# A change to a kernel

A Trainium2 kernel in raw Bass. Each change is traced through the code before it is run; then its result is given, and at the end why.

## The inputs

From the reference program:

~~~python
kernel_name = 'mk_flamingo_gated_d2_seqx_r8_1de002'
~~~

The reference program's inputs, by name, type and shape:

~~~text
x: float32 [32, 64, 512]
ctx_4096: float32 [32, 64, 512]
g_xattn: float32 [2]
g_ffn: float32 [2]
L0_xattn_Wq: float32 [512, 64]
L0_xattn_Wk: float32 [512, 64]
L0_xattn_Wv: float32 [512, 64]
L0_xattn_Wo: float32 [64, 512]
L0_xattn_bo: float32 [64]
L0_xattn_g: float32 [1, 64, 1]
L0_ffn_W_res: float32 [16, 512]
L0_ffn_W_pre: float32 [4, 512]
L0_ffn_W_post: float32 [4, 512]
L0_ffn_H_res_base: float32 [4, 4]
L0_ffn_H_pre_base: float32 [4]
L0_ffn_H_post_base: float32 [4]
L0_ffn_gate: float32 [1]
L0_ffn_W_branch: float32 [128, 128]
L1_ffn_gate_w: float32 [16, 512]
L1_ffn_bias: float32 [16]
L1_ffn_Wg: float32 [16, 256, 512]
L1_ffn_Wu: float32 [16, 256, 512]
L1_ffn_Wd: float32 [16, 512, 256]
L1_ffn_Sg: float32 [256, 512]
L1_ffn_Su: float32 [256, 512]
L1_ffn_Sd: float32 [512, 256]
~~~

## The kernel

This version passes the check below. Parts that the changes do not touch are left out, as marked.

~~~python
from contextlib import ExitStack
import concourse.bass as bass
from concourse import mybir
class Count:
    def __init__(self, engine, semaphore):
        self.engine, self.semaphore = engine, semaphore
        self.value, self.index, self.per_turn = 0, 0, 0
    def loop(self, index, per_turn):
        self.index, self.per_turn, self.first = index, per_turn, self.value
    def done(self, turns):
        assert self.value == self.first + self.per_turn, (self.value - self.first, self.per_turn)
        self.value = self.first + turns * self.per_turn
        self.index, self.per_turn = 0, 0
    def mark(self, instruction):
        instruction.then_inc(self.semaphore, 1)
        self.value += 1
        return self.value
    def wait(self, mark=None):
        value = self.value if mark is None else mark
        self.engine.wait_ge(self.semaphore, self.index * self.per_turn + value if self.per_turn else value)
    def link(self, instruction):
        self.mark(instruction)
        self.wait()
def flamingo_program(nc, x, ctx_kv, wq, wk, wv, wo, bo, rms_gain, gates, w24, base24, sig_gate, w_branch,
                     gate_w, bias, wgu, wd, consts, out, stop=None):
    f32, f32r, i32 = mybir.dt.float32, mybir.dt.float32r, mybir.dt.int32
    ALU, ACT, AX = mybir.AluOpType, mybir.ActivationFunctionType, mybir.AxisListType.X
    ROWS, N = x.shape
    P = 128
    T = ROWS // P
    C = 64
    HD = wq.shape[1]
    HC = HD // P
    NC = N // P
    HEADS = 8
    D = HD // HEADS
    SCALE = D ** -0.5
    DH1 = 8
    G1 = C // DH1
    S = 4
# ... lines 41 to 50 left out
    with ctx:
        def sb(name, shape, dt=f32):
            return ctx.enter_context(nc.sbuf_tensor(name, shape, dt))
        def sem(name):
            return ctx.enter_context(nc.semaphore(name))
        x_all = sb("x_all", [P, T, N])
# ... lines 57 to 63 left out
        ident, kv_mask, batch_of = cst[:, 0:P], cst[:, P:2 * P], cst[:, 2 * P:2 * P + 2]
        gts = sb("gts", [P, 4])
        tanh_g = sb("tanh_g", [P, 4])
        bo_sb = sb("bo_sb", [P, 1])
        rg_sb = sb("rg_sb", [P, 1])
        gain0 = sb("gain0", [P, 1])
        w24_sb = sb("w24_sb", [P, NC, 24])
        b24_sb = sb("b24_sb", [P, 24])
        sg_sb = sb("sg_sb", [P, 1])
        sgt = sb("sgt", [P, 4])
        wb_sb = sb("wb_sb", [P, P])
        gw_sb = sb("gw_sb", [P, NC, E])
        gwh = sb("gwh", [P, NC, E], f32r)
        gwl = sb("gwl", [P, NC, E], f32r)
        bias_sb = sb("bias_sb", [P, E])
# ... lines 79 to 85 stand in the diff
        dve_own = sem("dve_own")
        o_stored = sem("o_stored")
        s_tanh = sem("s_tanh")
        s_mt = sem("s_mt")
        s_mtc = sem("s_mtc")
        sctx_ready = sem("sctx_ready")
# ... lines 92 to 94 left out
        ek_ready = sem("ek_ready")
        tk_done = sem("tk_done")
        evk = sem("evk")
        qp_done = sem("qp_done")
        qsub_done = sem("qsub_done")
        eq_ready = sem("eq_ready")
        rq_ready = sem("rq_ready")
        p_ready = sem("p_ready")
        tq_done = sem("tq_done")
        evq = sem("evq")
        ctx_high = sem("ctx_high")
        y_high = sem("y_high")
        y32_ready = sem("y32_ready")
        g_done = sem("g_done")
        gsb_done = sem("gsb_done")
# ... lines 110 to 115 stand in the diff
        nm1_ready = sem("nm1_ready")
        e1_ready = sem("e1_ready")
        ct_done = sem("ct_done")
        ct_copied = sem("ct_copied")
        e1t_done = sem("e1t_done")
        e1t_copied = sem("e1t_copied")
        kv_done = sem("kv_done")
        kv_copied = sem("kv_copied")
# ... lines 124 to 129 left out
        def at(tensor, t, *rest):
            alone = isinstance(t, int) and len(tensor.shape) > 2
            return tensor[(slice(None), t if alone else bass.ds(t, 1), *rest)]
        def rsqrt(own, v, y, a, b):
            own.link(nc.vector.tensor_scalar(y.bitcast(i32), v.bitcast(i32), 1, None, ALU.logical_shift_right))
            own.link(nc.vector.tensor_scalar(y.bitcast(i32), y.bitcast(i32), -1.0, 1597463007.0, ALU.mult, ALU.add))
            for _ in range(4):
                own.link(nc.vector.tensor_tensor(a, y, y, ALU.mult))
                own.link(nc.vector.tensor_tensor(b, a, v, ALU.mult))
                own.link(nc.vector.tensor_scalar(a, b, -0.5, 1.5, ALU.mult, ALU.add))
                own.link(nc.vector.tensor_tensor(y, y, a, ALU.mult))
        def ln_rstd(own, t0=0, t1=T):
            v, p, q = ln_tmp[:, 0, t0:t1], ln_tmp[:, 1, t0:t1], ln_tmp[:, 1, T + t0:T + t1]
            own.link(nc.vector.tensor_scalar(v, mv[:, t0:t1, 1], LN_EPS, None, ALU.add))
            rsqrt(own, v, rstd[:, t0:t1], p, q)
        O = ExitStack()
        o_all = O.enter_context(nc.sbuf_tensor("o_all", [P, T, N], f32))
        ss = O.enter_context(nc.sbuf_tensor("ss", [P, T, 2 * NC], f32))
        own = Count(nc.vector, dve_own)
        A = ExitStack()
        with A:
            def sa(name, shape, dt=f32):
                return A.enter_context(nc.sbuf_tensor(name, shape, dt))
            ct = sa("ct", [P, 2, N])
            wq32 = sa("wq32", [P, HD])
            wk32 = sa("wk32", [P, HD])
            wqh, wql = sa("wqh", [P, HD], f32r), sa("wql", [P, HD], f32r)
            wkh, wkl = sa("wkh", [P, HD], f32r), sa("wkl", [P, HD], f32r)
            wv_sb = sa("wv_sb", [P, HC, C])
            wo_sb = sa("wo_sb", [P, HC, C])
            mt = sa("mt", [P, HEADS, C])
            y32 = sa("y32", [P, N])
            sctx = sa("sctx", [P, 2, N], f32r)
            sy = sa("sy", [P, 2, N], f32r)
            ctxT = sa("ctxT", [P, 2, NC, P])
            e1 = sa("e1", [P, N])
            e1T = sa("e1T", [P, NC, P])
            nm1 = sa("nm1", [P, 1])
            s1 = sa("s1", [P, 2])
            nmax = sa("nmax", [P, 8])
            sk = sa("sk", [P, 8])
            rsk = sa("rsk", [P, 4])
            ek = sa("ek", [P, 2, N])
            ekT = sa("ekT", [P, 4, NC, P])
            mx = sa("mx", [P, 2, HEADS])
            qs = sa("qs", [P, 2, HD])
            eq = sa("eq", [P, 4, HD])
            sumq = sa("sumq", [P, 4, HEADS])
            rq = sa("rq", [P, 4, HEADS])
            pq_sb = sa("pq_sb", [P, 4, HD])
            pT = sa("pT", [P, 8, HC, P])
# ... lines 181 to 186 stand in the diff
            def tiles(engine, tile, own=None, per_pair=0):
                tile(0, 0)
                tile(1, 1)
                with engine.Fori(1, T // 2 - 1) as u:
                    if own:
                        own.loop(u - 1, per_pair)
# ... lines 193 to 198 left out
            def real(t, s, behind):
                return not isinstance(t, int) or 0 <= 8 * t + s - behind < 8 * T
            with nc.Block() as block:
                @block.sync
                def _(sp):
                    for dst, src in ((cst, consts), (wk32, wk), (wq32, wq), (bo_sb, bo), (rg_sb, rms_gain), (gts, gates),
                                     (b24_sb, base24), (sg_sb, sig_gate), (wb_sb, w_branch), (bias_sb, bias)):
# ... lines 206 to 220 left out
                        refill(2 * u, 0)
                        refill(2 * u + 1, 1)
                NW = 14 * 16
                @block.tensor
                def _(pe):
                    pe.wait_ge(dma_w, NW)
# ... lines 227 to 241 stand in the diff
                    def prep2(t, parity):
                        pe.wait_ge(ct_copied, t + 1)
                        pe.wait_ge(e1_ready, t + 1)
                        for i in range(NC):
                            last = nc.tensor.transpose(pm[:, i * P:(i + 1) * P], e1[:, i * P:(i + 1) * P], ident)
                        last.then_inc(e1t_done, 1)
                    def prep3(t, parity):
                        pe.wait_ge(e1t_copied, t + 1)
                        for i in range(NC):
                            last = nc.tensor.matmul(pm[:, 0:P], e1T[:, i, :], ctxT[:, parity, i, :],
                                                    start=(i == 0), stop=(i == NC - 1))
                        last.then_inc(kv_done, 1)
                    def tile(t, parity):
# ... lines 255 to 267 stand in the diff
                                nc.tensor.matmul(pq[s % 2][:, :], sy[:, b, c * P:(c + 1) * P], wqh[:, :],
                                                 start=True, stop=False)
                                nc.tensor.matmul(pq[s % 2][:, :], sy[:, b, c * P:(c + 1) * P], wql[:, :],
                                                 start=False, stop=True).then_inc(qp_done, 1)
                                pe.wait_ge(sctx_ready, j + 1)
                                at_least(pe, ek_ready, g)
                                nc.tensor.matmul(pk[:, :], wkh[:, c * P:(c + 1) * P], sctx[:, b, :],
# ... lines 275 to 311 stand in the diff
                                                            ctxT[:, tp, i, C * bb:C * bb + C],
# ... lines 313 to 325 stand in the diff
                    prep2(0, 0)
                    prep3(0, 0)
                    tiles(nc.tensor, tile)
                @block.scalar
                def _(act):
                    act.wait_ge(dma_w, NW)
# ... lines 332 to 338 stand in the diff
                        if not isinstance(t, int) or t > 0:
                            at_least(act, g_done, 8 * t - 8)
                        nc.scalar.activation(ctxT[:, parity, :, :], pm[:, :].rearrange("p (i c) -> p i c", c=P),
                                             ACT.Copy).then_inc(ct_copied, 1)
                        act.wait_ge(nm1_ready, t + 1)
                        at_least(act, e1t_done, t)
                        nc.scalar.activation(e1[:, :], ct[:, parity, :], ACT.Exp, bias=nm1[:, :],
                                             accum_out=s1[:, 0:1]).then_inc(e1_ready, 1)
                    def prep2(t, parity):
                        act.wait_ge(e1t_done, t + 1)
                        at_least(act, kv_done, t)
                        nc.scalar.activation(e1T[:, :, :], pm[:, :].rearrange("p (i c) -> p i c", c=P),
                                             ACT.Copy).then_inc(e1t_copied, 1)
                    def high(source, parts, b, ready):
                        r = slice(C * b, C * b + C)
                        nc.scalar.activation(parts[r, b, :], source[r, :], ACT.Copy).then_inc(ready, 1)
                    def high_parts(t, parity, b):
                        at_least(act, kp_done, 8 * t + 4 * b - 4)
                        high(ct[:, parity, :], sctx, b, ctx_high)
                        act.wait_ge(y32_ready, t + 1)
                        at_least(act, qp_done, 8 * t + 4 * b - 4)
                        high(y32, sy, b, y_high)
                    def tile(t, parity):
# ... lines 362 to 404 stand in the diff
                    prep2(0, 0)
                    tiles(nc.scalar, tile)
                @block.gpsimd
# ... lines 408 to 418 stand in the diff
                                                        ALU.mult).then_inc(p_ready, 1)
                    tiles(nc.gpsimd, tile)
                @block.vector
                def _(dve):
                    dve.wait_ge(dma_w, NW)
                    for w, hi, lo in ((wk32, wkh, wkl), (wq32, wqh, wql)):
                        own.link(nc.vector.tensor_copy(hi[:, :], w[:, :]))
                        own.mark(nc.vector.tensor_tensor(lo[:, :], w[:, :], hi[:, :].bitcast(f32), ALU.subtract))
                    own.link(nc.vector.tensor_copy(gwh[:, :, :], gw_sb[:, :, :]))
                    own.mark(nc.vector.tensor_tensor(gwl[:, :, :], gw_sb[:, :, :], gwh[:, :, :].bitcast(f32), ALU.subtract))
                    dve.wait_ge(s_tanh, 1)
                    own.link(nc.vector.tensor_scalar(gain0[:, :], rg_sb[:, :], tanh_g[:, 0:1], float(C) ** 0.5,
# ... lines 431 to 438 left out
                    def low(source, parts, b, ready):
                        r, q = slice(C * b, C * b + C), slice(C * (1 - b), C * (1 - b) + C)
                        nc.vector.tensor_tensor(parts[q, b, :], source[r, :], parts[r, b, :].bitcast(f32),
                                                ALU.subtract).then_inc(ready, 1)
# ... lines 443 to 448 left out
                    def prep(t, parity):
                        dve.wait_ge(ctx_loaded[parity], 16 * (t // 2 + 1) if isinstance(t, int) else 8 * (t - parity) + 16)
                        at_least(dve, e1_ready, t)
                        nc.vector.tensor_reduce(nm1[:, :], ct[:, parity, :], AX, ALU.max, negate=True).then_inc(nm1_ready, 1)
                        at_least(dve, sy_ready, 2 * t)
                        nc.vector.tensor_scalar(y32[:, :], at(x_all, t), at(mv, t, slice(0, 1)), at(rstd, t),
                                                ALU.subtract, ALU.mult).then_inc(y32_ready, 1)
                    def prep_kv(t):
                        dve.wait_ge(kv_done, t + 1)
                        dve.wait_ge(e1_ready, t + 1)
                        own.link(nc.vector.reciprocal(s1[:, 1:2], s1[:, 0:1]))
                        nc.vector.scalar_tensor_tensor(out=at(kv1_all, t), in0=pm[:, 0:P], scalar=s1[:, 1:2], in1=kv_mask,
                                                       op0=ALU.mult, op1=ALU.mult).then_inc(kv_copied, 1)
                    def tile(t, parity):
                        for s in range(8):
                            b, c = s // 4, s % 4
                            g, j = 8 * t + s, 2 * t + b
                            k = (s - 1) % 4
                            if real(t, s, 0):
                                dve.wait_ge(kp_done, g + 1)
                                nc.vector.tensor_reduce(nmax[:, s:s + 1], pk[:, :], AX, ALU.max,
                                                        negate=True).then_inc(kmax_ready, 1)
# ... lines 471 to 492 stand in the diff
                                at_least(dve, o_done, 4 * j - 8)
                                for half in range(2):
# ... lines 495 to 522 stand in the diff
                            if isinstance(t, int) and t == 0 and s == 6:
                                ln_rstd(own, 4, T)
                    prep(0, 0)
                    low_ctx(0, 0, 0)
                    low_y(0, 0)
                    prep_kv(0)
                    tiles(nc.vector, tile, own, 42)
        def at_least(engine, semaphore, value):
            if not isinstance(value, int) or value > 0:
                engine.wait_ge(semaphore, value)
        def turns(engine, n, body, own=None, per_turn=0):
# ... lines 534 to 540 left out
        def row_stats(own, t, place):
            nc.vector.sem_inc(waits_over)
            own.link(nc.vector.bn_stats(stats[:, place, :], at(x_all, t)))
            nc.vector.sem_inc(waits_over)
            own.link(nc.vector.bn_aggr(moments[:, place, :], stats[:, place, :]))
            own.mark(nc.vector.tensor_scalar(at(mv, t), moments[:, place, :], 1.0, None, ALU.mult))
        def dump(where):
            if stop == where:
                with nc.Block() as block2:
                    @block2.sync
                    def _(sp):
                        if where == "A":
                            sp.dma_start(out.rearrange("(t p) n -> p t n", p=P), o_all[:, :, :]).then_inc(out_stored, 16)
# ... lines 554 to 566 left out
        r_all = O.enter_context(nc.sbuf_tensor("r_all", [P, T, 2 * NC], f32))
        rt = O.enter_context(nc.sbuf_tensor("rt", [P, 2, 2 * NC, C], f32))
        scaled = O.enter_context(nc.sbuf_tensor("scaled", [P, 2, N], f32))
# ... lines 570 to 573 left out
        with nc.Block() as block:
            @block.scalar
            def _(act):
                act.wait_ge(norm_ready, 1)
                def step(t, parity, reuse):
                    if reuse:
                        act.wait_ge(spread, t - 1)
                    nc.scalar.activation(rt[:, parity, :, :],
                                         r_all[:, t if isinstance(t, int) else bass.ds(t, 1), :].rearrange(
                                             "p a k -> p (a k)" if not isinstance(t, int) else "p k -> p k")
                                         .unsqueeze(2).broadcast_to([P, 2 * NC, C]), ACT.Copy).then_inc(rt_ready, 1)
# ... lines 585 to 590 left out
            def _(pe):
                def step(t, parity, reuse):
# ... lines 593 to 595 left out
                    for i in range(NC):
                        last = nc.tensor.matmul(psum[parity][:, i * P:(i + 1) * P],
                                                rt[:, parity, 2 * i:2 * i + 2, :].rearrange("p b c -> p (b c)"),
                                                ident, start=True, stop=True)
# ... lines 600 to 606 left out
            def _(dve):
                flat, rflat = ss[:, :, :].rearrange("p t k -> p (t k)"), r_all[:, :, :].rearrange("p t k -> p (t k)")
# ... lines 609 to 611 left out
                def pair(u):
                    for parity in range(2):
                        t = 2 * u + parity
                        dve.wait_ge(spread, t + 1)
                        nc.vector.tensor_tensor(scaled[:, parity, :], at(o_all, t), psum[parity][:, :],
                                                ALU.mult).then_inc(x_normed, 1)
                        dve.wait_ge(x_normed, t + 1)
                        own.link(nc.vector.scalar_tensor_tensor(out=at(x_all, t), in0=scaled[:, parity, :],
                                                                scalar=gain0[:, :], in1=at(x_all, t),
                                                                op0=ALU.mult, op1=ALU.add))
                        row_stats(own, t, parity)
                turns(nc.vector, T // 2, pair, own, 8)
                own.wait()
# ... lines 625 to 637 left out
        with ExitStack() as R:
            y4 = R.enter_context(nc.sbuf_tensor("y4", [P, GROUP, N], f32))
            yT = R.enter_context(nc.sbuf_tensor("yT", [P, GROUP, NC, P], f32))
            y_ready, y_turned, yT_ready, lg_done, lg_copied = (
                sem(n) for n in ("y_ready", "y_turned", "yT_ready", "lg_done", "lg_copied"))
            with nc.Block() as block:
                @block.vector
                def _(dve):
                    def group(u):
                        at_least(dve, y_turned, GROUP * u)
                        for i in range(GROUP):
                            t = GROUP * u + i
                            nc.vector.tensor_scalar(y4[:, i, :], at(x_all, t), at(mv, t, slice(0, 1)), at(rstd, t),
                                                    ALU.subtract, ALU.mult).then_inc(y_ready, 1)
# ... lines 652 to 655 left out
                    own.link(nc.vector.tensor_scalar(v, ms, RMS_EPS, None, ALU.add))
# ... lines 657 to 663 left out
                def _(pe):
                    def group(u):
# ... lines 666 to 672 left out
                        def logits(i):
# ... lines 674 to 683 left out
                def _(act):
                    def group(u):
                        def copy(i):
# ... lines 687 to 689 left out
                            nc.scalar.activation(yT[:, i, :, :].rearrange("p c n -> p (c n)"), psum[i][:, :],
                                                 ACT.Copy).then_inc(yT_ready, 1)
                        def logits(i):
                            at_least(act, lg_done, GROUP * u + i + 1)
                            nc.scalar.activation(at(lg, GROUP * u + i), psum[4 + i][:, 0:24],
                                                 ACT.Copy).then_inc(lg_copied, 1)
# ... lines 696 to 700 left out
        with ExitStack() as R:
            def rb(name, shape):
                return R.enter_context(nc.sbuf_tensor(name, shape, f32))
# ... lines 704 to 721 left out
            with nc.Block() as block:
# ... lines 723 to 743 left out
                def _(dve):
                    V = nc.vector
                    def ask(instruction, wait=True):
                        instruction.then_inc(to_act, 1)
                        calls.value += 1
                        if wait:
                            calls.wait()
# ... lines 751 to 761 left out
                    with V.Fori(0, (ITERS - 1) // BLOCK) as k:
# ... lines 763 to 774 left out
                        ask(V.tensor_copy(cb[:, 0:1], csum[:, 0:1]), wait=False)
# ... lines 776 to 801 left out
        with ExitStack() as R:
# ... lines 803 to 806 left out
            with nc.Block() as block:
                @block.tensor
                def _(pe):
                    with nc.tensor.Fori(0, T // 2) as u:
                        for i in range(2):
                            t = 2 * u + i
                            at_least(pe, xp_ready, t + 1)
                            nc.tensor.transpose(psum[i][:, 0:P], xp[:, i, :], ident).then_inc(xp_turned, 1)
# ... lines 815 to 818 left out
                def _(act):
                    with nc.scalar.Fori(0, T // 2) as u:
                        for i in range(2):
                            at_least(act, xp_turned, 2 * u + i + 1)
                            nc.scalar.activation(xpT[:, i, :], psum[i][:, 0:P], ACT.Copy).then_inc(xpT_ready, 1)
                @block.vector
                def _(dve):
                    V = nc.vector
                    with V.Fori(0, T // 2) as u:
                        own.loop(u, 2 * (1 + S - 1 + S * S + S + 3))
                        for i in range(2):
# ... lines 830 to 847 left out
                            for j in range(S):
                                for k in range(S):
                                    if j:
                                        own.wait(marks[k])
# ... lines 852 to 855 left out
                            for k in range(S):
                                own.wait(marks[k])
# ... lines 858 to 860 left out
                            own.wait()
                            row_stats(own, t, i)
                        own.done(T // 2)
                    own.wait()
# ... lines 865 to 868 left out
        with ExitStack() as R:
            def rc(name, shape):
                return R.enter_context(nc.sbuf_tensor(name, shape, f32))
# ... lines 872 to 881 left out
            with nc.Block() as block:
# ... lines 883 to 909 left out
                def _(act):
                    def group(u):
                        b = GROUP * u
                        def exps(i):
# ... lines 914 to 916 left out
                            nc.scalar.activation(e4[:, i, :], q4[:, i, :], ACT.Exp).then_inc(exp_rdy, 1)
                        def copy(i):
# ... lines 919 to 921 left out
                            nc.scalar.activation(qT[:, i, :], psum[2 + i % 2][:, :], ACT.Copy).then_inc(qT_rdy, 1)
# ... lines 923 to 925 left out
                def _(pool):
                    def group(u):
                        b = GROUP * u
                        def probs(i):
# ... lines 930 to 932 left out
                            nc.gpsimd.tensor_copy(kvf[:, i, :], at(kv1_all, b + i)).then_inc(kvf_rdy, 1)
# ... lines 934 to 941 left out
                def _(dve):
                    V = nc.vector
                    def group(u):
                        b = GROUP * u
                        def norm(i):
                            if i == 0:
                                at_least(dve, y_trn, b)
                            V.tensor_scalar(y4[:, i, :], at(x_all, b + i), at(mv, b + i, slice(0, 1)), at(rstd, b + i),
                                            ALU.subtract, ALU.mult).then_inc(y_rdy, 1)
                        def shift(i):
# ... lines 952 to 955 left out
                            V.tensor_tensor(grouped(q4[:, i, :]), grouped(psum[i % 2][:, :]), spread_g(mx4[:, i, :]),
                                            ALU.subtract).then_inc(sub_rdy, 1)
                        def sums_(i):
# ... lines 959 to 962 left out
                            V.reciprocal(rc4[:, i, :], su4[:, i, :]).then_inc(rcp_rdy, 1)
                        def update(i):
                            at_least(dve, o_rdy, b + i + 1)
                            V.scalar_tensor_tensor(out=at(x_all, b + i), in0=psum[4 + i % 2][:, :],
                                                   scalar=tanh_g[:, 1:2], in1=at(x_all, b + i),
                                                   op0=ALU.mult, op1=ALU.add).then_inc(x_rdy, 1)
# ... lines 969 to 972 left out
                    own.wait()
# ... lines 974 to 979 left out
        with ExitStack() as R:
            def rd(name, shape):
                return R.enter_context(nc.sbuf_tensor(name, shape, f32))
# ... lines 983 to 991 left out
            with nc.Block() as block:
                @block.vector
                def _(dve):
                    V = nc.vector
                    def group(u):
                        b = GROUP * u
                        def norm(i):
                            if i == 0:
                                at_least(dve, y_trn, b)
                            V.tensor_scalar(y4[:, i, :], at(x_all, b + i), at(mv, b + i, slice(0, 1)), at(rstd, b + i),
                                            ALU.subtract, ALU.mult).then_inc(y_rdy, 1)
                        def low(i):
                            at_least(dve, hi_rdy, b + i + 1)
                            cols = bass.ds((b + i) * P, P)
                            V.tensor_tensor(xl[:, :, cols], psum[i][:, :].rearrange("p (c n) -> p c n", n=P),
                                            xh[:, :, cols].bitcast(f32), ALU.subtract).then_inc(lo_rdy, 1)
                        staggered(((norm, 0), (low, 1)))
                        at_least(dve, sco_rdy, u + 1)
                        V.tensor_copy(sc[:, bass.ds(b, GROUP), :],
                                      psum[5][:, 0:GROUP * E].rearrange("p (t e) -> p t e", e=E)).then_inc(sco_cp, 1)
# ... lines 1012 to 1025 left out
                    own.wait()
# ... lines 1027 to 1030 left out
                    own.wait()
# ... lines 1032 to 1041 left out
                def _(act):
                    def group(u):
                        b = GROUP * u
                        for i in range(GROUP):
                            at_least(act, y_trn, b + i + 1)
                            nc.scalar.activation(xh[:, :, bass.ds((b + i) * P, P)],
                                                 psum[i][:, :].rearrange("p (c n) -> p c n", n=P),
                                                 ACT.Copy).then_inc(hi_rdy, 1)
                        at_least(act, gate_rdy, u + 1)
                        nc.scalar.activation(s16[:, :], psum[4][0:E, :], ACT.Copy).then_inc(gate_cp, 1)
# ... lines 1052 to 1054 left out
                    nc.scalar.activation(flat_sc, flat_sc, ACT.Exp, scale=-1.0).then_inc(exp_ans, 1)
# ... lines 1056 to 1083 left out
        with ExitStack() as R:
# ... lines 1085 to 1105 left out
            with nc.Block() as block:
# ... lines 1107 to 1123 left out
                def _(pool):
                    def split(n, parity):
# ... lines 1126 to 1130 left out
                        nc.gpsimd.tensor_tensor(wl[parity][:, :], w32[:, :], wh[parity][:, :].bitcast(f32),
                                                ALU.subtract).then_inc(w_split, 1)
# ... lines 1133 to 1179 left out
                def _(act):
                    def expert(n, parity, carry):
                        for tb in range(TB):
                            for ic in range(IC):
# ... lines 1184 to 1186 left out
                                nc.scalar.activation(sg2[:, ic, :], psum[2 * ic][:, :], ACT.Silu).then_inc(silu_done, 1)
                    all_experts(nc.scalar, expert)
                @block.vector
                def _(dve):
                    V = nc.vector
                    def hidden(n, tb, ic):
# ... lines 1193 to 1199 left out
                        V.tensor_tensor(zl[:, tb % 2, ic, :], z32[:, ic, :], zh[:, tb % 2, ic, :].bitcast(f32),
                                        ALU.subtract).then_inc(z_ready, 1)
                    def add(n, tb):
                        for tt in range(4):
                            t = 4 * tb + tt
                            dve.wait_ge(down_done, 4 * (TB * n + tb) + tt + 1)
                            V.scalar_tensor_tensor(out=x_all[:, t, :], in0=psum[4 + tt][:, :],
                                                   scalar=at(cw, n, slice(t, t + 1)), in1=x_all[:, t, :],
                                                   op0=ALU.mult, op1=ALU.add).then_inc(acc_done, 1)
# ... lines 1209 to 1218 left out
def kernel(x, ctx_4096, g_xattn, g_ffn, L0_xattn_Wq, L0_xattn_Wk, L0_xattn_Wv, L0_xattn_Wo, L0_xattn_bo, L0_xattn_g,
# ... lines 1220 to 1231 left out
    B, C, N = x.shape
    H = L1_ffn_Sg.shape[1]
    I = L1_ffn_Sg.shape[0]
    E = L1_ffn_Wg.shape[0]
    P = 128
# ... lines 1237 to 1274 left out
~~~

## The check

Each version is built for the chip and then run in the instruction-level simulator with its race detector on. The run must end, and the outputs must be finite and agree with the reference within bounds. A version can fail by a data race, a semaphore race, a deadlock, NaN or inf, wrong values, a read of memory that it has not written, or a refusal by the build. The simulator fills memory that was never written with NaN and refuses most reads of bytes that still belong to an earlier tile.

## Change 1, to the kernel above

~~~diff
--- before.py
+++ after.py
@@ -79,7 +79,7 @@
         lg = sb("lg", [P, T, 24])
         cw = sb("cw", [P, E + 1, T])
         psum = [ctx.enter_context(nc.psum_tensor(f"bank{i}", [P, 512], f32)) for i in range(8)]
-        pk, pq, trk, trq, pg, po, pm = psum[0], psum[1:3], *psum[3:8]
+        pk, pq, tr, pg, po, pm = psum[0], psum[1:3], psum[3], psum[4], psum[5:7], psum[7]
         dma_w = sem("dma_w")
         dma_x = [sem(f"dma_x{i}") for i in range(4)]
         ctx_loaded = [sem(f"ctx_loaded{i}") for i in range(2)]
@@ -110,6 +110,10 @@
         a_done = sem("a_done")
         at_done = sem("at_done")
         o_done = sem("o_done")
+        ot_ready = sem("ot_ready")
+        o_turned = sem("o_turned")
+        half_summed = sem("half_summed")
+        quarters_ready = sem("quarters_ready")
         sq_ready = sem("sq_ready")
         ssq_done = sem("ssq_done")
         ss_copied = sem("ss_copied")
@@ -181,6 +185,9 @@
             g_sb = sa("g_sb", [P, HD])
             aT = sa("aT", [P, 2, HC, C])
             sq = sa("sq", [P, N])
+            oT = sa("oT", [P, N])
+            halves = sa("halves", [P, HEADS, D // 2])
+            quarters = sa("quarters", [P, 2, HEADS, D // 4])
             def at_least(engine, semaphore, value):
                 if not isinstance(value, int) or value > 0:
                     engine.wait_ge(semaphore, value)
@@ -227,15 +234,15 @@
                     for half in range(2):
                         for h in range(HEADS):
                             r = D * (h % 2)
-                            last = nc.tensor.matmul((pk, trk)[h % 2][C * half:C * half + C, C * (h // 2):C * (h // 2) + C],
+                            last = nc.tensor.matmul((pk, tr)[h % 2][C * half:C * half + C, C * (h // 2):C * (h // 2) + C],
                                                     wv_sb[r:r + D, h // 2, :], wo_sb[r:r + D, h // 2, :],
                                                     start=True, stop=True)
                     last.then_inc(s_mt, 1)
                     pe.wait_ge(s_mtc, 2)
                     def prep(t, parity):
                         pe.wait_ge(ctx_loaded[parity], 16 * (t // 2 + 1) if isinstance(t, int) else 8 * (t - parity) + 16)
+                        at_least(pe, at_done, 2 * t - 1 + (0 if isinstance(t, int) and t == 0 else -1))
                         at_least(pe, kv_copied, t)
-                        at_least(pe, ss_copied, t - 2)
                         for i in range(NC):
                             last = nc.tensor.transpose(pm[:, i * P:(i + 1) * P], ct[:, parity, i * P:(i + 1) * P], ident)
                         last.then_inc(ct_done, 1)
@@ -255,13 +262,13 @@
                         for s in range(8):
                             b, c = s // 4, s % 4
                             g, j = 8 * t + s, 2 * t + b
-                            if c == 2 and real(t, s, 6):
-                                r = slice(C * (1 - b), C * (1 - b) + C)
-                                at_least(pe, gsb_done, j)
-                                for h in range(HC):
-                                    last = nc.tensor.matmul(pg[:, h * P:(h + 1) * P], g_sb[r, h * P:(h + 1) * P],
-                                                            mt[r, 2 * h:2 * h + 2, :], start=True, stop=True)
-                                last.then_inc(a_done, 1)
+                            if real(t, s, 1):
+                                at_least(pe, ek_ready, g)
+                                at_least(pe, evq, g - 4)
+                                for i in range(NC):
+                                    last = nc.tensor.transpose(tr[:, i * P:(i + 1) * P],
+                                                               ek[:, (s - 1) % 2, i * P:(i + 1) * P], ident)
+                                last.then_inc(tk_done, 1)
                             if real(t, s, 0):
                                 pe.wait_ge(sy_ready, j + 1)
                                 at_least(pe, qsub_done, g - 1)
@@ -275,37 +282,29 @@
                                                  start=True, stop=False)
                                 nc.tensor.matmul(pk[:, :], wkl[:, c * P:(c + 1) * P], sctx[:, b, :],
                                                  start=False, stop=True).then_inc(kp_done, 1)
-                            if real(t, s, 1):
-                                at_least(pe, ek_ready, g)
-                                at_least(pe, evk, g - 1)
-                                for i in range(NC):
-                                    last = nc.tensor.transpose(trk[:, i * P:(i + 1) * P],
-                                                               ek[:, (s - 1) % 2, i * P:(i + 1) * P], ident)
-                                last.then_inc(tk_done, 1)
                             if real(t, s, 3):
                                 at_least(pe, p_ready, g - 2)
+                                at_least(pe, evk, g if not isinstance(t, int) else min(g, 8 * T))
                                 at_least(pe, evq, g - 3)
                                 for h in range(HC):
-                                    last = nc.tensor.transpose(trq[:, h * P:(h + 1) * P],
+                                    last = nc.tensor.transpose(tr[:, h * P:(h + 1) * P],
                                                                pq_sb[:, (s - 3) % 4, h * P:(h + 1) * P], ident)
                                 last.then_inc(tq_done, 1)
-                            if real(t, s, 7):
-                                bb, i = (s - 7) % 8 // 4, (s - 7) % 4
-                                jj = 2 * t + bb - (2 if s < 7 else 0)
-                                at_least(pe, at_done, jj + 1)
-                                at_least(pe, evq, g - 6)
-                                if s == 7:
-                                    at_least(pe, sq_ready, t)
+                            if real(t, s, 8):
+                                at_least(pe, at_done, j - 1)
+                                at_least(pe, evq, g - 7)
+                                if s == 0:
+                                    at_least(pe, ss_copied, t - 2)
                                 for h in range(HC):
-                                    last = nc.tensor.matmul(po[C * bb:C * bb + C, i * P:(i + 1) * P],
-                                                            aT[:, bb, h, :], pT[:, (s - 7) % 8, h, :],
+                                    last = nc.tensor.matmul(po[1 - parity][:, c * P + C * b:c * P + C * b + C],
+                                                            pT[:, s, h, :], aT[:, b, h, :],
                                                             start=(h == 0), stop=(h == HC - 1))
                                 last.then_inc(o_done, 1)
                             if real(t, s, 2):
                                 bb, h = (s - 2) % 8 // 4, (s - 2) % 4
                                 at_least(pe, evk, g - 1)
                                 if h == 0:
-                                    at_least(pe, at_done, 2 * t + bb)
+                                    at_least(pe, gsb_done, j - 1)
                                 tp = parity if s > 1 else 1 - parity
                                 for i in range(NC):
                                     last = nc.tensor.matmul(pg[C * bb:C * bb + C, h * P:(h + 1) * P],
@@ -313,13 +312,27 @@
                                                             ekT[:, (s - 2) % 4, i, :],
                                                             start=(i == 0), stop=(i == NC - 1))
                                 last.then_inc(g_done, 1)
-                            if s in (4, 5, 6) and real(t, 0, -8):
-                                (prep, prep2, prep3)[s - 4](t + 1, 1 - parity)
-                            if s == 2 and real(t, 0, 16):
+                            if c == 2 and real(t, s, 6):
+                                r = slice(C * (1 - b), C * (1 - b) + C)
+                                at_least(pe, gsb_done, j)
+                                at_least(pe, at_done, j - 1)
+                                at_least(pe, kv_copied, t + 1 + b if not isinstance(t, int) else min(t + 1 + b, T))
+                                for h in range(HC):
+                                    last = nc.tensor.matmul(pm[:, h * P:(h + 1) * P], g_sb[r, h * P:(h + 1) * P],
+                                                            mt[r, 2 * h:2 * h + 2, :], start=True, stop=True)
+                                last.then_inc(a_done, 1)
+                            if s in (3, 4, 5) and real(t, 0, -8):
+                                (prep, prep2, prep3)[s - 3](t + 1, 1 - parity)
+                            if s == 1 and real(t, 0, 16):
+                                at_least(pe, ot_ready, t - 1)
+                                for i in range(NC):
+                                    last = nc.tensor.transpose(po[parity][:, i * P:(i + 1) * P],
+                                                               oT[:, i * P:(i + 1) * P], ident)
+                                last.then_inc(o_turned, 1)
+                            if s == 3 and real(t, 0, 16):
                                 at_least(pe, sq_ready, t - 1)
-                                at_least(pe, ss_copied, t - 2)
                                 for i in range(NC):
-                                    last = nc.tensor.matmul(pm[:, P + 2 * i:P + 2 * i + 2], sq[:, i * P:(i + 1) * P],
+                                    last = nc.tensor.matmul(po[parity][:, 2 * i:2 * i + 2], sq[:, i * P:(i + 1) * P],
                                                             batch_of, start=True, stop=True)
                                 last.then_inc(ssq_done, 1)
                     prep(0, 0)
@@ -332,7 +345,7 @@
                     nc.scalar.activation(tanh_g[:, :], gts[:, :], ACT.Tanh).then_inc(s_tanh, 1)
                     act.wait_ge(s_mt, 1)
                     for i in range(2):
-                        nc.scalar.activation(mt[:, i:HEADS:2, :], (pk, trk)[i][:, 0:HEADS // 2 * C].rearrange(
+                        nc.scalar.activation(mt[:, i:HEADS:2, :], (pk, tr)[i][:, 0:HEADS // 2 * C].rearrange(
                             "p (h c) -> p h c", c=C), ACT.Copy, scale=SCALE).then_inc(s_mtc, 1)
                     def prep(t, parity):
                         act.wait_ge(ct_done, t + 1)
@@ -362,43 +375,47 @@
                         for s in range(8):
                             b, c = s // 4, s % 4
                             g, j = 8 * t + s, 2 * t + b
-                            if s == 7 and real(t, 0, 8):
-                                at_least(act, o_done, 8 * t)
-                                nc.scalar.activation(at(o_all, t - 1), po[:, :], ACT.Identity,
-                                                     bias=bo_sb[:, :]).then_inc(o_stored, 1)
-                                at_least(act, ssq_done, t - 1)
-                                nc.scalar.activation(sq[:, :], po[:, :], ACT.Square,
-                                                     bias=bo_sb[:, :]).then_inc(sq_ready, 1)
+                            if real(t, s, 1):
+                                at_least(act, tk_done, g)
+                                at_least(act, g_done, g - 4)
+                                nc.scalar.activation(ekT[:, (s - 1) % 4, :, :], tr[:, :].rearrange(
+                                    "p (i c) -> p i c", c=P), ACT.Copy).then_inc(evk, 1)
                             if real(t, s, 0):
                                 act.wait_ge(kmax_ready, g + 1)
                                 at_least(act, tk_done, g - 1)
                                 nc.scalar.activation(ek[:, s % 2, :], pk[:, :], ACT.Exp, bias=nmax[:, s:s + 1],
                                                      accum_out=sk[:, s:s + 1]).then_inc(ek_ready, 1)
-                            if c == 1 and real(t, s, 5):
+                            if real(t, s, 3):
+                                at_least(act, tq_done, g - 2)
+                                at_least(act, o_done, g - 10)
+                                nc.scalar.activation(pT[:, (s - 3) % 8, :, :], tr[:, :].rearrange(
+                                    "p (h c) -> p h c", c=P), ACT.Copy).then_inc(evq, 1)
+                            if real(t, s, 0):
+                                act.wait_ge(qsub_done, g + 1)
+                                at_least(act, p_ready, g - 3)
+                                nc.scalar.activation(eq[:, s % 4, :], qs[:, s % 2, :], ACT.Exp).then_inc(eq_ready, 1)
+                            if c == 2 and real(t, s, 6):
                                 r = slice(C * (1 - b), C * (1 - b) + C)
                                 at_least(act, g_done, 4 * j)
                                 at_least(act, a_done, j - 1)
                                 nc.scalar.activation(g_sb[r, :], pg[r, :], ACT.Copy).then_inc(gsb_done, 1)
-                            if real(t, s, 1):
-                                at_least(act, tk_done, g)
-                                at_least(act, g_done, g - 4)
-                                nc.scalar.activation(ekT[:, (s - 1) % 4, :, :], trk[:, :].rearrange(
-                                    "p (i c) -> p i c", c=P), ACT.Copy).then_inc(evk, 1)
-                            if real(t, s, 0):
-                                act.wait_ge(qsub_done, g + 1)
-                                at_least(act, p_ready, g - 3)
-                                nc.scalar.activation(eq[:, s % 4, :], qs[:, s % 2, :], ACT.Exp).then_inc(eq_ready, 1)
-                            if real(t, s, 3):
-                                at_least(act, tq_done, g - 2)
-                                at_least(act, o_done, g - 10)
-                                nc.scalar.activation(pT[:, (s - 3) % 8, :, :], trq[:, :].rearrange(
-                                    "p (h c) -> p h c", c=P), ACT.Copy).then_inc(evq, 1)
-                            if s == 0 and real(t, s, 0):
+                            if real(t, 0, 16):
+                                if s == 0:
+                                    at_least(act, o_done, 8 * t - 8)
+                                    nc.scalar.activation(oT[:, :], po[parity][:, :], ACT.Copy).then_inc(ot_ready, 1)
+                                if s == 2:
+                                    at_least(act, o_turned, t - 1)
+                                    nc.scalar.activation(at(o_all, t - 2), po[parity][:, :], ACT.Identity,
+                                                         bias=bo_sb[:, :]).then_inc(o_stored, 1)
+                                    at_least(act, ssq_done, t - 2)
+                                    nc.scalar.activation(sq[:, :], po[parity][:, :], ACT.Square,
+                                                         bias=bo_sb[:, :]).then_inc(sq_ready, 1)
+                            if s == 0 and real(t, 0, 0):
                                 high_parts(t, parity, 1)
+                            if s == 3 and real(t, 0, -8):
+                                prep(t + 1, 1 - parity)
                             if s == 4 and real(t, 0, -8):
-                                prep(t + 1, 1 - parity)
                                 high_parts(t + 1, 1 - parity, 0)
-                            if s == 5 and real(t, 0, -8):
                                 prep2(t + 1, 1 - parity)
                     prep(0, 0)
                     high_parts(0, 0, 0)
@@ -408,11 +425,21 @@
                 def _(pool):
                     def tile(t, parity):
                         for s in range(8):
+                            g = 8 * t + s
                             if real(t, s, 1):
-                                g = 8 * t + s
-                                k = (s - 1) % 4
-                                at_least(pool, rq_ready, g)
-                                at_least(pool, tq_done, g - 4)
+                                e = eq[:, (s - 1) % 4, :].rearrange("p (h d) -> p h d", d=D)
+                                at_least(pool, eq_ready, g)
+                                at_least(pool, quarters_ready, g - 1)
+                                nc.gpsimd.tensor_tensor(halves[:, :, :], e[:, :, 0:D // 2], e[:, :, D // 2:D],
+                                                        ALU.add).then_inc(half_summed, 1)
+                                at_least(pool, half_summed, g)
+                                at_least(pool, rq_ready, g - 2)
+                                nc.gpsimd.tensor_tensor(quarters[:, (s - 1) % 2, :, :], halves[:, :, 0:D // 4],
+                                                        halves[:, :, D // 4:D // 2], ALU.add).then_inc(quarters_ready, 1)
+                            if real(t, s, 2):
+                                k = (s - 2) % 4
+                                at_least(pool, rq_ready, g - 1)
+                                at_least(pool, tq_done, g - 5)
                                 nc.gpsimd.tensor_tensor(pq_sb[:, k, :].rearrange("p (h d) -> p h d", d=D),
                                                         eq[:, k, :].rearrange("p (h d) -> p h d", d=D),
                                                         rq[:, k, :].unsqueeze(2).broadcast_to([P, HEADS, D]),
@@ -471,22 +498,7 @@
                                 dve.wait_ge(qp_done, g + 1)
                                 logits = pq[s % 2][:, :].rearrange("p (h d) -> p h d", d=D)
                                 maxima = own.mark(nc.vector.tensor_reduce(mx[:, s % 2, :], logits, AX, ALU.max))
-                            if real(t, s, 1):
-                                at_least(dve, eq_ready, g)
-                                at_least(dve, rq_ready, g - 4)
-                                summed = own.mark(nc.vector.reduce_sum(
-                                    sumq[:, k, :], eq[:, k, :].rearrange("p (h d) -> p h d", d=D), axis=AX))
-                            if real(t, s, 0):
-                                own.wait(maxima)
-                                at_least(dve, eq_ready, g - 1)
-                                nc.vector.tensor_tensor(qs[:, s % 2, :].rearrange("p (h d) -> p h d", d=D), logits,
-                                                        mx[:, s % 2, :].unsqueeze(2).broadcast_to([P, HEADS, D]),
-                                                        ALU.subtract).then_inc(qsub_done, 1)
-                            if real(t, s, 1):
-                                own.wait(summed)
-                                at_least(dve, p_ready, g - 4)
-                                nc.vector.reciprocal(rq[:, k, :], sumq[:, k, :]).then_inc(rq_ready, 1)
-                            if c == 2 and real(t, s, 6):
+                            if c == 3 and real(t, s, 7):
                                 at_least(dve, a_done, j)
                                 at_least(dve, ek_ready, 4 * j)
                                 own.link(nc.vector.reciprocal(rsk[:, :], sk[:, 4 * (1 - b):4 * (1 - b) + 4]))
@@ -495,28 +507,38 @@
                                     r = slice(C * half, C * half + C)
                                     last = nc.vector.tensor_tensor(
                                         aT[r, 1 - b, :, :],
-                                        pg[r, :].rearrange("p (h o) -> p h o", o=P)[:, :, C * half:C * half + C],
+                                        pm[r, :].rearrange("p (h o) -> p h o", o=P)[:, :, C * half:C * half + C],
                                         rsk[r, :].unsqueeze(2).broadcast_to([C, HC, C]), ALU.mult)
                                     if half == 0:
                                         own.mark(last)
                                 last.then_inc(at_done, 1)
+                            if real(t, s, 0):
+                                own.wait(maxima)
+                                at_least(dve, eq_ready, g - 1)
+                                nc.vector.tensor_tensor(qs[:, s % 2, :].rearrange("p (h d) -> p h d", d=D), logits,
+                                                        mx[:, s % 2, :].unsqueeze(2).broadcast_to([P, HEADS, D]),
+                                                        ALU.subtract).then_inc(qsub_done, 1)
+                            if real(t, s, 1):
+                                at_least(dve, quarters_ready, g)
+                                own.link(nc.vector.reduce_sum(sumq[:, k, :], quarters[:, (s - 1) % 2, :, :], axis=AX))
+                                at_least(dve, p_ready, g - 4)
+                                nc.vector.reciprocal(rq[:, k, :], sumq[:, k, :]).then_inc(rq_ready, 1)
                             if real(t, 0, 0):
                                 if s == 1:
                                     low_ctx(t, parity, 1)
                                 if s == 2:
                                     low_y(t, 1)
                             if real(t, 0, -8):
-                                if s == 4:
+                                if s == 3:
                                     prep(t + 1, 1 - parity)
                                 if s == 5:
                                     low_ctx(t + 1, 1 - parity, 0)
+                                    prep_kv(t + 1)
                                 if s == 6:
                                     low_y(t + 1, 0)
-                                if s == 7:
-                                    prep_kv(t + 1)
-                            if s == 3 and real(t, 0, 16):
+                            if s == 4 and real(t, 0, 16):
                                 at_least(dve, ssq_done, t - 1)
-                                nc.vector.tensor_copy(at(ss, t - 2), pm[:, P:P + 2 * NC]).then_inc(ss_copied, 1)
+                                nc.vector.tensor_copy(at(ss, t - 2), po[parity][:, 0:2 * NC]).then_inc(ss_copied, 1)
                             if isinstance(t, int) and t == 0 and s < 6:
                                 tile_stats(4 + 2 * s)
                                 tile_stats(5 + 2 * s)
~~~

### Trace

1. The diff in order.
   - PSUM names: `trk`, `trq` (banks 3, 4) become one `tr` (bank 3). `pg` moves to bank 4, `po` to banks 5 and 6, `pm` stays on 7.
   - Four new semaphores: `ot_ready`, `o_turned`, `half_summed`, `quarters_ready`.
   - New SBUF: `oT`, `halves`, `quarters`.
   - PE preamble uses `tr`; `prep` gains an `at_done` wait and drops `ss_copied`.
   - PE tile: the `ek` transpose moves to the head of the step; both transposes write `tr`; the output matmul is turned round into `po[1 - parity]`; the A matmul goes into `pm`; preps move to s = 3, 4, 5; an `oT` transpose is added; the sums of squares go into `po[parity]`.
   - ACT: evacuations reordered, `oT` copy and store in three pieces.
   - Pool: two adds build `halves` and `quarters`; the product moves one step later.
   - DVE: `reduce_sum` over `quarters`, the A evacuation at c == 3 from `pm`, `prep_kv` at s = 5, `ss` from `po`.

2. Does the DVE count still match 42 per pair? Per tile: 8 `maxima` marks, 8 linked `reduce_sum`, 2 linked `rsk`, 2 half marks, 1 in `prep_kv`: 21. The removed `summed` marks were also 8. Two tiles give 42, so the assertion holds.

3. Space and operands. `oT` is 2048 bytes, `halves` 8*32*4 = 1024, `quarters` 2*8*16*4 = 1024: 4 KiB per partition. The total cannot be formed because many allocations are left out. The Pool adds touch SBUF only; the Trainium skill (PSUM page) bars GpSimd from PSUM, and none of its new operands is there. All eight banks are used once.

4. Pool: is `halves` safe? Step g writes it after `quarters_ready` ≥ g-1, so the former reader has finished, and the second add waits `half_summed` ≥ g. `quarters` slot (g-1)%2 was last read for item g-3, and `rq_ready` ≥ g-2 follows that item's reduction. DVE reads after `quarters_ready` ≥ g. This closes.

5. `po`. At tile t, s = 0, PE writes `po[1 - parity]`; the previous reader of that bank is the `ss` copy in tile t-1, which brings `ss_copied` to t-2, the value waited for. Inside tile t: eight groups per tile give `o_done` 8t-8, then the `oT` copy, then `ot_ready` t-1, the transpose, `o_turned` t-1, store and Square, `sq_ready` t-1, the sums, `ssq_done` t-1, the `ss` copy. For t = 2 these are 8, 1, 1, 1, 1. Each hand-over has its wait.

6. `pm`. A at s = 2 waits `kv_copied` t+1 (prep_kv(t) in tile t-1) and at s = 6 t+2 (prep_kv(t+1) at DVE s = 5). `prep(t + 1)` waits `at_done` 2t, reached by DVE at s = 3 of tile t. For t = 1: A at s = 2 has j = 2 and `at_done` goes to 2 = 2t. Closed by `at_least(pe, at_done, 2 * t - 1 + ...)`.

7. `pg`. G for half bb begins after `gsb_done` j-1; for t = 1, s = 2, j = 2 that is 1, the copy of tile 0's first half at ACT s = 6. The other half lies in other quadrants, where the skill's PSUM page reports no collision. Closed.

8. Could the waits form a cycle? PE step g: `ek_ready` g comes from ACT step g-1; `evk` g comes from the first copy of ACT step g, which needs `tk_done` g, issued just before on PE; `p_ready` g-2 comes from Pool step g-1 with `rq_ready` g-2 from DVE step g-2. PE s = 1 needs `ot_ready` from ACT s = 0, and PE s = 3 needs Square from ACT s = 2, which needs only PE s = 1. No cycle appears.

9. Now `tr`, shared by two streams. At step g PE does the `ek` transpose for item g-1, then the `pq_sb` transpose for item g-3. The second waits `evk` ≥ g, exactly the copy of item g-1, so that direction is closed.

10. The other direction: at step g the `ek` transpose overwrites what the step g-1 `pq_sb` transpose wrote, item g-4. ACT's copy of item n takes `evq` to n+1, so the copy of g-4 gives `evq` = g-3. The line waits `at_least(pe, evq, g - 4)`, one less.

11. Does something else cover that copy? The other wait is `at_least(pe, ek_ready, g)`. In ACT step g-1 the order is: `evk` copy, `ek` Exp (which makes `ek_ready` g), then the `pT` copy. So `ek_ready` g fires before the copy of item g-4.

12. By hand, first trip: PE s = 3 transposes item 0 into `tr`, `tq_done` = 1. PE then does G for item 1 (`evk` ≥ 2) and `prep(1, 1)` (`kv_copied` ≥ 1, from DVE's prologue; its `at_done` value is 0). PE s = 4 waits `ek_ready` ≥ 4 and `evq` ≥ 0, which is no wait. ACT step 3 does the Exp of item 3, giving 4, and only later reads `tr[:, :]` into `pT[:, 0]` under `tq_done` ≥ 1. Nothing puts that read before the PE write.

13. Middle trip, t = 1, s = 1, g = 9: waits are `ek_ready` ≥ 9 and `evq` ≥ 5, while item 5's copy makes 6. PE at s = 0 waits `evq` only up to 5, in the `pq_sb` transpose. Still open. The later `evq` ≥ g-3 stands behind the overwriting transposes.

14. The consequence: PE writes bank 3, all quadrants, while ACT may read it. The skill's PSUM page says a TensorE write and a ScalarE read of one bank and quadrant are not arbitrated and collide. The missing order exists on every schedule, so the race detector has it in tile 0; wrong `pT` values would be secondary. The forecast is a data race on `tr` between the `ek` transpose and the `pT` copy.

Verdict before the run: it fails with a data race (chance of passing: 4 in 100).

### Result

The version failed with a data race.

~~~text
PsumBankConflict: PSUM bank conflict (core 0): PE WRITE(bank3) and the earlier Activation READ(bank3) both use PSUM bank 3, partitions 0-31, and nothing orders them: the earlier instruction is Activation instruction #21 and engine PE is only synchronized with Activation instructions through #20.
Prior Instruction I-2081 : ACT Activation wait:S[tq_done]>=1 out=[dt.float32@pT_set:[[4096, 128], [1, 512]]] in=[dt.float32@bank3_set:[[512, 128], [1, 512]], 0, 1, 0] func=ActivationFunctionType.Copy  update:S[evq]++1
Current Instruction I-224 :  PE Matmult wait:S[ek_ready]>=4 out=[dt.float32@bank3_set:[[512, 128], [1, 128]]] in=[dt.float32@cst_set:[[258, 128], [1, 128]], dt.float32@ek_set+512:[[1024, 128], [1, 128]]] start_tensor_calc=True stop_tensor_calc=True is_transpose=True tile_size=(128, 128) tile_position=(0, 0) 
~~~

## Trying a fix

Steps 10 to 12 found this fault. Activation instruction #21 is the `pT` copy under `tq_done`>=1; PE, waiting `ek_ready`>=4 at I-224, is ordered only through #20. The `ek` transpose needs `evq` >= g - 3, which is 1 at g = 4.

~~~diff
--- before.py
+++ after.py
@@ -265,5 +265,5 @@
                             if real(t, s, 1):
                                 at_least(pe, ek_ready, g)
-                                at_least(pe, evq, g - 4)
+                                at_least(pe, evq, g - 3)
                                 for i in range(NC):
                                     last = nc.tensor.transpose(tr[:, i * P:(i + 1) * P],
~~~

The copy of item g-4 raises `evq` to g-3, so the new wait puts each `ek` transpose after the last read of `tr`. That copy runs in ACT step g-1 and needs only `tq_done` g-3 from PE step g-1 and an older `o_done`, so no cycle forms. No count or space changes. The remaining risk is a second fault in the `po`, `pm` or `pg` hand-overs, but their waits recount correctly. Chance of passing: 88 in 100.

The patched version passed the check.

The run confirms that `evq` ≥ g-3 cures the fault in the simulator; the patched version was not run on a chip. It adds only the order that one shared bank needs, and gives up the overlap of the `ek` transpose with the `pT` copy before it. The forecast's "needs only `tq_done` g-3" and an older `o_done` is false: that copy also stands behind the Exp, which waits `kmax_ready` ≥ g. Moving the `pT` copy ahead of the Exp is another place to mend, not run.

## Why change 1 failed

The deciding rule is in the Trainium skill's PSUM page: a TensorE write and a ScalarE read of one bank and quadrant are not arbitrated. They raise `PSUM_COLLISION` and can return wrong data, so a run on a chip could go wrong whenever the two overlap (not run).

Before the change, `trk` and `trq` were separate banks, and each transpose waited for its own stream's last copy: `evk` ≥ g-1 and `evq` ≥ g-3.

The trace in hindsight. The forecast before the first run was right, and steps 10 and 11 decided it. Steps 12 and 13 hold as well.

Step 8 is false in "which needs only PE s = 1". Square also waits `ssq_done` ≥ t-2, and its ACT step first waits `tk_done` ≥ 8t+2, which PE s = 2 gives. No cycle follows, because PE s = 2 comes before PE s = 3.

Step 3 formed no space total because allocations are left out. The result shows that the build passed, and the patched version's pass settles the rest in the simulator.

To carry over. When two transpose streams with separate PSUM banks are merged into one, recount the waits so that each stream's write comes after the evacuation of what was last written there, by either stream. A neighbouring semaphore from the evacuating engine gives that order only if the instruction that raises it is ordered after that copy; otherwise a wait for the copy's own semaphore gives it.
